# A change to a kernel

A Trainium2 kernel in raw Bass. Each change is traced through the code before it is run; then its result is given, and at the end why.

## The inputs

From the reference program:

~~~python
kernel_name = 'mk_flamingo_gated_d4_seqx_r8_7754f0'
~~~

The reference program's inputs, by name, type and shape:

~~~text
x: float32 [8, 56, 256]
ctx_2048: float32 [8, 1500, 256]
itok_BxS_0_1023: int32 [8, 56]
mask_BxS2_bk0: bool [8, 1500]
mask_BxSxS2_ff0: float32 [8, 56, 1500]
g_xattn: float32 [4]
g_ffn: float32 [4]
L0_xattn_norm_w: float32 [256]
L0_xattn_wq: float32 [256, 256]
L0_xattn_wk: float32 [256, 256]
L0_xattn_wv: float32 [256, 256]
L0_xattn_wo: float32 [256, 256]
L0_xattn_wg: float32 [256, 256]
L0_ffn_gate_w: float32 [16, 256]
L0_ffn_w1: float32 [16, 352, 256]
L0_ffn_w2: float32 [16, 256, 176]
L0_ffn_shared_w1: float32 [704, 256]
L0_ffn_shared_w2: float32 [256, 352]
L1_xattn_W_kvc: float32 [256, 64]
L1_xattn_W_dq: float32 [256, 96]
L1_xattn_W_uq: float32 [96, 2048]
L1_xattn_W_qr: float32 [96, 1024]
L1_xattn_W_uk: float32 [64, 2048]
L1_xattn_W_kr: float32 [64, 64]
L1_xattn_W_uv: float32 [64, 2048]
L1_xattn_W_o: float32 [2048, 256]
L1_ffn_w_router: float32 [256, 16]
L1_ffn_we1: float32 [16, 256, 128]
L1_ffn_we3: float32 [16, 256, 128]
L1_ffn_we2: float32 [16, 128, 256]
L1_ffn_ws1: float32 [256, 512]
L1_ffn_ws3: float32 [256, 512]
L1_ffn_ws2: float32 [512, 256]
L2_xattn_wq: float32 [256, 256]
L2_xattn_bq: float32 [256]
L2_xattn_wk: float32 [256, 256]
L2_xattn_bk: float32 [256]
L2_xattn_wv: float32 [256, 256]
L2_xattn_bv: float32 [256]
L2_xattn_wo: float32 [256, 256]
L2_xattn_bo: float32 [256]
L2_ffn_router_gate: float32 [8, 256]
L2_ffn_expert_gate_up: float32 [8, 256, 256]
L2_ffn_expert_down: float32 [8, 128, 256]
L3_xattn_W_fc: float32 [256, 256]
L3_xattn_b_fc: float32 [256]
L3_xattn_W_q: float32 [256, 256]
L3_xattn_b_q: float32 [256]
L3_xattn_W_k: float32 [256, 256]
L3_xattn_b_k: float32 [256]
L3_xattn_W_v: float32 [256, 256, 1, 1]
L3_xattn_b_v: float32 [256]
L3_ffn_router_w: float32 [256, 8]
L3_ffn_gate_up_w: float32 [8, 256, 256]
L3_ffn_down_w: float32 [8, 128, 256]
L3_ffn_shared_gate_w: float32 [256, 128]
L3_ffn_shared_up_w: float32 [256, 128]
L3_ffn_shared_down_w: float32 [128, 256]
~~~

## The kernel

This version passes the check below. Parts that the changes do not touch are left out, as marked.

~~~python
import numpy as np
from contextlib import ExitStack
import concourse.bass as bass
from concourse import mybir
NSUB = 8
NB, NQ, QP = 8, 56, 64
TT, D, KT = 4, 256, 2
NTOK = NB * QP
NCTX, CH, NCH = 1500, 500, 3
CT, NCT = 125, 12
NH, NP, HD = 16, 8, 16
NEG = -1.0e30
MOE = [dict(I=96, U=36, E=16, K=6, per=2), dict(I=128, U=20, E=16, K=4, per=1),
       dict(I=128, U=8, E=8, K=2, per=1), dict(I=128, U=9, E=8, K=2, per=1)]
MOE_BASE = [0, 36, 56, 64]
LOOK, NW = 8, 9
GT, NG = 8, 7
GW = GT * NW
WB = NQ * NW
GR, NGT = 126, 4
R, QC, HDL = 64, 96, 128
SCALE1 = float(1.0 / np.sqrt(192.0).astype(np.float32))
def flamingo_kernel(nc, A, out):
# ... lines 24 to 27 left out
    with ctx:
        def sb(name, shape, dt=F32):
            return ctx.enter_context(nc.sbuf_tensor(name, shape, dt))
        sems = {}
        def sem(name):
            if name not in sems:
                sems[name] = ctx.enter_context(nc.semaphore(name))
            return sems[name]
# ... lines 36 to 39 left out
        tmp = sb("tmp", [128, TT, D])
        hT = sb("hT", [128, KT, NTOK])
        qT = sb("qT", [128, KT, NTOK])
        oT = sb("oT", [128, KT, NTOK])
        ident = sb("ident", [128, 128])
# ... lines 45 to 52 left out
        lg = sb("lg", [128, 10, TT, 16])
# ... lines 54 to 59 left out
        w3 = w0[:, 0:4]
        gw = sb("gw", [128, 4, KT, 16])
        wu = sb("wu", [128, 4, KT, 2 * 128])
        wd = sb("wd", [128, 4, D])
        ws = sb("ws", [128, 3, 2, KT, D], F32R)
        same_place = ctx.enter_context(ExitStack())
        SUP = same_place.enter_context(nc.sbuf_tensor("SUP", [128, 2, KT, NCTX], F32R))
        C = same_place.enter_context(nc.sbuf_tensor("C", [128, 2, KT, NCTX], F32R))
        K = same_place.enter_context(nc.sbuf_tensor("K", [128, 2, KT, NCTX], F32R))
        Qb = same_place.enter_context(nc.sbuf_tensor("Qb", [128, 2, KT, 8 * QP], F32R))
        same_place.close()
        maskf = same_place.enter_context(nc.sbuf_tensor("maskf", [128, 2, NCTX], F32))
# ... lines 72 to 79 stand in the diff
        qlo = oT
        sup_f = h[:, :, :].rearrange("p t d -> p (t d)")[:, 0:2 * CH].rearrange("p (r n) -> p r n", r=2)
        mx = sb("mx", [128, 4, 4])
        nm = sb("nm", [128, 4])
        rsum = sb("rsum", [128, 2, NP])
        rinv = sb("rinv", [128, 2, NP])
        oTs = sb("oTs", [128, 2, D])
        meanT = sb("meanT", [128, KT, NB])
        segf = sb("segf", [128, NB * NQ])
        seg = qT[:, 0, 0:NB * NQ].bitcast(I32)
# ... lines 90 to 98 left out
        wuqT = kflat[:, 0:1536].rearrange("p (h n) -> p h n", h=16)
        wukT = kflat[:, 1536:2560].rearrange("p (h n) -> p h n", h=16)
        wuvT = kflat[:, 2560:3584].rearrange("p (h n) -> p h n", h=16)
        wqr2 = kflat[0:QC, 3584:4608].rearrange("p (h n) -> p h n", h=16)
        wdq = kflat[:, 4608:4800].rearrange("p (k n) -> p k n", k=2)
        wkvc = kflat[:, 4800:4928].rearrange("p (k n) -> p k n", k=2)
        wkr = kflat[0:R, 4928:5056]
        wstk = kflat[:, 5056:5120]
        blk = kflat[:, 5120:5192]
        jrow = kflat[:, 5192:5201]
        kvm = kflat[:, 5201:5705]
        wo1 = win[:, 6000:10096].rearrange("p (h n) -> p h n", h=16)
        ocT = win[:, 6000:10096].rearrange("p (h n) -> p h n", h=8)
        wcomb = win[0:QC, 10096:12144].rearrange("p (h n) -> p h n", h=16)
# ... lines 113 to 119 left out
        qeff = area[:, 0:8192].rearrange("p (b h q) -> p b h q", b=NB, h=16)
        madd = [area[:, 8192:8192 + WB], sflat[:, 2520:2520 + WB]]
        kvn = [y[0:GW].rearrange("p k n -> p (k n)")[:, 0:896].rearrange("p (g c) -> p g c", g=NG)
               for y in (oT[:, :, :], h[:, :, :])]
        PT1 = qT[0:GW, :, :].rearrange("p k n -> p (k n)")[:, 0:896].rearrange("p (g c) -> p g c", g=NG)
        aflat = acc[:, :, :].rearrange("p t d -> p (t d)")
        kid, valid = aflat[:, 0:504], aflat[:, 504:1008]
        cosq = tmp[:, 0:2, :].rearrange("p t d -> p (t d)")
        sinq = tmp[:, 2:4, :].rearrange("p t d -> p (t d)")
# ... lines 129 to 138 stand in the diff
            return y.rearrange("p (b q) -> p b q", q=QP)[:, :, 0:NQ]
        ATT = {0: 0, 2: 1, 3: 2}
        NPROJ = {0: 12, 2: 12, 3: 18}
        PB = (0, 1, 2, 7)
# ... lines 143 to 145 left out
        def _(pool):
            def split_weights(m, src):
                n = 2 * split_count[0]
                nc.gpsimd.tensor_copy(ws[:, m, 0, :, :], src).then_inc(sem("ws_split"), 1)
                pool.wait_ge(sem("ws_split"), n + 1)
                nc.gpsimd.tensor_tensor(ws[:, m, 1, :, :], src, ws[:, m, 0, :, :].bitcast(F32), ALU.subtract
                                        ).then_inc(sem("ws_split"), 1)
                split_count[0] += 1
            split_count = [0]
            def context_rest(l, b):
                for j in range(4):
                    pool.wait_ge(sem("ctx_hi"), b * 4 + (32 * ATT[l] + j + 1))
                    pool.sem_inc(sem("waits_met"), 1)
                    o, c0 = j // 2, NCTX // 2 * (j % 2)
                    nc.gpsimd.tensor_tensor(C[:, 1, o, c0:c0 + NCTX // 2], ctxT[:, o, c0:c0 + NCTX // 2],
                                            C[:, 0, o, c0:c0 + NCTX // 2].bitcast(F32), ALU.subtract).then_inc(sem("ctx_lo"), 1)
            def support_rest(b):
                for g in range(FIRST):
                    pool.wait_ge(sem("k_lo"), b * 12 + (96 + g + 1))
                    pool.sem_inc(sem("waits_met"), 1)
# ... lines 166 to 184 stand in the diff
            def masks(b, bi):
                by9 = lambda y: y.rearrange("p (t j) -> p t j", j=NW)
                by72 = lambda y: y.rearrange("p (g n) -> p g n", g=NG)
                G_ = nc.gpsimd
                def step(k, ins):
                    ins.then_inc(sem("mask1_step"), 1)
                    pool.wait_ge(sem("mask1_step"), b * 7 + k)
                    pool.sem_inc(sem("waits_met"), 1)
                pool.wait_ge(sem("p1_taken"), b + 1)
                pool.sem_inc(sem("waits_met"), 1)
                step(1, G_.tensor_tensor(by9(kid), segf[:, bass.ds(b * NQ, NQ)].rearrange("p (t o) -> p t o", o=1).broadcast_to([128, NQ, NW]),
                                         jrow.rearrange("p (o j) -> p o j", o=1).broadcast_to([128, NQ, NW]), ALU.subtract))
# ... lines 197 to 203 left out
                G_.tensor_scalar(anyv[:, bi, 1, :], anyv[:, bi, 0, :], -1.0, 1.0, ALU.mult, ALU.add).then_inc(sem("mask1_made"), 1)
            with pool.Fori(0, NB // 2) as i:
                for bi in range(2):
# ... lines 207 to 210 left out
                    pool.sem_inc(sem("waits_met"), 1)
                    for t in range(NGT):
                        pool.indirect_dma_start(out=G[:, bi, t, :], out_offset=None, in_=A["ctxrows"],
# ... lines 214 to 217 left out
            if NSUB > 3:
                pool.wait_ge(sem("sub_done"), 3)
                pool.dma_start(w2, A["w2"]).then_inc(sem("w2_in"), 16)
                nc.gpsimd.memset(maskf[:, :, :], 0.0).then_inc(sem("mask_cleared"), 1)
# ... lines 222 to 241 stand in the diff
                a = ATT[l]
                sp.wait_ge(sem("ctx_lo"), b * 4 + (32 * a + 4))
                sp.sem_inc(sem("waits_met"), 1)
                if l == 0:
                    sp.wait_ge(sem("mean_done"), b * 2 + 2)
                    sp.sem_inc(sem("waits_met"), 1)
                sp.dma_start(ctxT, A["ctxT"][b]).then_inc(sem("ctx_in"), 16)
            sp.wait_ge(sem("x_cleared"), 1)
            for b in range(NB):
                sp.dma_start(x[QP * (b % 2):QP * (b % 2) + NQ, b // 2, :], A["x"][b]).then_inc(sem("x_in"), 16)
            load_context(0, 0)
            for dst, name in ((ident[:, :], "ident"), (turned_ident[:, :], "turned_ident"), (headmask[:, :], "headmask"), (cols[:, :], "cols"),
                              (w2n[:, :, :], "w2n"), (w0[:, :, :, :], "w0"), (gw[:, :, :, :], "gw")):
                sp.dma_start(dst, A[name]).then_inc(sem("const_in"), 16)
            sp.dma_start(tg[:, :], A["gates"].partition_broadcast(128)).then_inc(sem("const_in"), 16)
            sp.dma_start(seg, A["seg"].partition_broadcast(128)).then_inc(sem("const_in"), 16)
            sp.dma_start(gseg[0:GR, :], A["gseg"]).then_inc(sem("const_in"), 16)
            sp.dma_start(gidx[0:GR, 1:3, :], A["gconst"]).then_inc(sem("const_in"), 16)
            for r in range(3):
                sp.dma_start(rows[:, r, :], A["rows"][r].partition_broadcast(128)).then_inc(sem("const_in"), 16)
            def attention_loads(l):
                def load_mask(i, bi):
                    b = i * 2 + bi
                    if l == 0:
                        sp.wait_ge(sem("mask_used"), b + 1)
                        sp.sem_inc(sem("waits_met"), 1)
                        sp.dma_start(maskraw[:, bi, :], A["mask0"][b].partition_broadcast(128)).then_inc(sem(f"mask_in{bi}"), 16)
                    if l == 2:
                        sp.wait_ge(sem("mask_cleared"), 1)
                        sp.wait_ge(sem("mask_used"), b + (8 + 1))
                        sp.sem_inc(sem("waits_met"), 1)
                        for half in range(2):
                            sp.dma_start(maskf[QP * half:QP * half + NQ, bi, :], A["mask2"][b]).then_inc(sem(f"mask_in{bi}"), 16)
# ... lines 275 to 277 left out
                with sp.Fori(1, NB // 2) as i:
                    for bi in range(2):
                        load_context(l, i * 2 + bi)
                        load_mask(i, bi)
# ... lines 282 to 297 stand in the diff
                    for u in range(U - 1):
                        probabilities(u)
# ... lines 300 to 306 stand in the diff
                l = s // 2
# ... lines 308 to 313 stand in the diff
                    mixture_loads(l)
            sp.wait_ge(sem("sub_done"), NSUB)
            for b in range(NB):
                sp.dma_start(out[b], x[QP * (b % 2):QP * (b % 2) + NQ, b // 2, :]).then_inc(sem("stored"), 16)
            sp.wait_ge(sem("stored"), 16 * NB)
        @block.tensor
        def _(pe):
            n_tr = [0]
            def tokens_to_T(src):
                for k in range(KT):
                    for t in range(TT):
# ... lines 325 to 331 left out
                pe.wait_ge(sem("tr_dve"), n)
            def three_passes(out, w, x, k, first, last):
                for j, (wi, xi) in enumerate(((0, 0), (0, 1), (1, 0))):
                    ins = nc.tensor.matmul(out, w(wi, k), x(xi, k), start=first and j == 0, stop=last and j == 2)
                return ins
            def attention(l, part):
# ... lines 338 to 365 left out
                def project_rest(B, before):
                    src = C
                    if l == 3:
                        pe.wait_ge(sem("sup_lo"), B * 6 + 8)
                        features(B, FIRST, 0, SUP, before, PB)
                        src = SUP
# ... lines 372 to 451 left out
                with pe.Fori(0, NB // 2 - 1) as i:
                    batch(i * 2, True)
                    batch(i * 2 + 1, True)
                batch(NB - 2, True)
                batch(NB - 1, False)
            def mixture(l):
                I, U, base, E = MOE[l]["I"], MOE[l]["U"], MOE_BASE[l], MOE[l]["E"]
                wait_T()
                for t in range(TT):
                    for k in range(KT):
                        last = nc.tensor.matmul(P[7][:, 16 * t:16 * t + E], hT[:, k, 128 * t:128 * t + 128],
                                                gw[:, l, k, 0:E], start=k == 0, stop=k == 1)
                last.then_inc(sem("logits"), 1)
                if l == 3:
                    pe.wait_ge(sem("cw_ready"), 4)
# ... lines 467 to 511 stand in the diff
                    last = nc.tensor.matmul(P[hh // 8][0:QC, 64 * (hh % 8):64 * (hh % 8) + 64], wuqT[:, hh, :],
                                            wukT[:, hh, :], start=True, stop=True)
                for hh in range(NH):
                    r, hp = 64 * (hh % 2), hh // 2
                    last = nc.tensor.matmul(P[2 + hp // 2][r:r + 64, D * (hp % 2):D * (hp % 2) + D], wuvT[:, hh, :],
                                            wo1[:, hh, :], start=True, stop=True)
            def window():
                wait_T()
                for k in range(KT):
                    last = nc.tensor.matmul(P[6][0:QC, :], wdq[:, k, :], hT[:, k, :], start=k == 0, stop=k == 1)
# ... lines 522 to 550 left out
                def key_terms(b, bi):
                    pe.wait_ge(sem("kv_sb"), b + 1)
                    nc.tensor.matmul(P[1][:, 0:WB], wkr, keff[bi][0:R, :], start=True, stop=True).then_inc(sem("kr_psum"), 1)
# ... lines 554 to 557 left out
                def rotate(b):
                    pe.wait_ge(sem("prod_sb"), b + 1)
                    nc.tensor.matmul(P[0][64:128, 0:WB], wstk, prod, start=True, stop=True).then_inc(sem("krs_psum"), 1)
# ... lines 561 to 615 left out
            for s in range(NSUB):
                l = s // 2
                if s % 2 == 0 and l in ATT:
                    if l:
                        pe.wait_ge(sem("acc_done"), MOE_BASE[l] + 2)
# ... lines 621 to 633 left out
                src = hT
                if l == 3:
# ... lines 636 to 643 left out
                    src = oT
# ... lines 645 to 677 left out
        def _(act):
            n_tr = [0]
            def transposed(dst, scale=1.0):
                n_tr[0] += 1
                act.wait_ge(sem("tr_psum"), n_tr[0])
                nc.scalar.activation(dst[:, 0, :], P[6][:, :], ACT.Copy, scale=scale).then_inc(sem("tr_act"), 1)
            def root(dst, src, n):
                act.wait_ge(sem("var_ready"), n)
                nc.scalar.activation(dst, src, ACT.Sqrt).then_inc(sem("std_ready"), 1)
# ... lines 687 to 694 left out
            def attention(l, part):
# ... lines 696 to 699 left out
                def leads(B, g, banks=PB):
                    for o in range(KT):
                        for c in range(NCH):
                            act.wait_ge(sem("proj_done"), B * NPROJ[l] + (pd + g + 1))
                            src = P[banks[g % len(banks)]][:, 0:CH]
# ... lines 705 to 707 left out
                            elif l == 0:
                                nc.scalar.activation(K[:, 0, o, CH * c:CH * c + CH], src, ACT.Copy).then_inc(sem("k_hi"), 1)
# ... lines 710 to 752 left out
                with act.Fori(0, NB // 2 - 1) as i:
# ... lines 754 to 757 left out
            def mixture(l):
                I, U, base = MOE[l]["I"], MOE[l]["U"], MOE_BASE[l]
                act.wait_ge(sem("lg_ready"), l + 1)
                if l < 3:
# ... lines 762 to 776 stand in the diff
                nc.scalar.activation(mkv[0:R, :], P[7][0:R, 0:NB], ACT.Copy, scale=1.0 / NCTX)
                for j in range(2):
                    last = nc.scalar.activation(wcomb[:, 8 * j:8 * j + 8, 0:R],
                                                P[j][0:QC, :].rearrange("p (h n) -> p h n", h=8), ACT.Copy)
                last.then_inc(sem("pre1_act"), 1)
                for hh in range(NH):
                    act.wait_ge(sem("qh_psum"), hh + 1)
                    nc.scalar.activation(qeff[0:64, :, hh, :], P[hh % 4][0:64, :].rearrange("p (b q) -> p b q", b=NB),
                                         ACT.Copy).then_inc(sem("qn_taken"), 1)
                act.wait_ge(sem("qr_taken"), NH)
                def take_rows(b, bi):
                    act.wait_ge(sem("g_turned"), b + (2 + 1))
                    nc.scalar.activation(gT[:, 0, :], P[0][:, 0:WB], ACT.Copy)
                    nc.scalar.activation(csT, P[2][:, 0:WB], ACT.Copy).then_inc(sem("g_act"), 1)
                def take_queries(b, bi):
                    nc.scalar.activation(qb1[bi], qeff[:, bass.ds(b, 1), :, :].rearrange("p b h q -> p q (b h)"),
                                         ACT.Copy).then_inc(sem("qb1_sb"), 1)
                def take_keys(b, bi):
                    act.wait_ge(sem("kvn_psum"), b + 1)
                    src = P[2][0:GW, 0:NG * R].rearrange("p (g n) -> p g n", g=NG)
# ... lines 797 to 799 left out
                    nc.scalar.activation(keff[bi][64:128, :], P[0][64:128, 0:WB], ACT.Copy).then_inc(sem("keff_sb"), 1)
                def batch(i, bi, more):
# ... lines 802 to 805 left out
                    nc.scalar.activation(P1, P1, ACT.Exp, scale=SCALE1).then_inc(sem("e1_sb"), 1)
# ... lines 807 to 826 left out
            for s in range(NSUB):
# ... lines 828 to 832 left out
                    attention(l, "first")
                root(sm[:, 1, :], sm[:, 0, :], nr)
                if s == 0:
                    nr += 1
# ... lines 837 to 842 stand in the diff
                    continue
                if l == 1:
                    window()
                    continue
# ... lines 847 to 860 left out
        def _(dve):
            steps, n_tr, n_root, signals = [0], [0], [0], [0]
            V = nc.vector
            def step(ins):
                steps[0] += 1
                ins.then_inc(sem("dve_step"), 1)
                dve.wait_ge(sem("dve_step"), steps[0])
            def signal(name, n=1):
                signals[0] += 1
                V.memset(flags[:, signals[0]:signals[0] + 1], 0.0).then_inc(sem(name), n)
            def wide(col, n):
                return col.rearrange("p (t o) -> p t o", o=1).broadcast_to([128, TT, n])
            def transposed(dst, scale=None):
                n_tr[0] += 1
                dve.wait_ge(sem("tr_psum"), n_tr[0])
                if scale is None:
                    V.tensor_copy(dst[:, 1, :], P[7][:, :]).then_inc(sem("tr_dve"), 1)
                else:
                    V.tensor_scalar(dst[:, 1, :], P[7][:, :], scale, None, ALU.mult).then_inc(sem("tr_dve"), 1)
            def inverse_root():
                n_root[0] += 1
                V.tensor_scalar(sm[:, 0, :], sm[:, 0, :], 1.0, None, ALU.mult).then_inc(sem("var_ready"), 1)
# ... lines 883 to 903 left out
            def residual(g, y):
                V.scalar_tensor_tensor(x[:, :, :].rearrange("p t d -> p (t d)"), y, tg[:, g:g + 1],
                                       x[:, :, :].rearrange("p t d -> p (t d)"), ALU.mult, ALU.add
                                       ).then_inc(sem("sub_done"), 1)
                dve.wait_ge(sem("sub_done"), (2 * g + 1) if g < 4 else 2 * (g - 4) + 2)
            def attention(l, part):
# ... lines 910 to 913 left out
                def queries(B):
                    for e, src in enumerate((qT, qlo)):
                        for k in range(KT):
                            V.tensor_tensor(Qb[:, e, k, :].rearrange("p (e q) -> p e q", e=8),
                                            src[:, k, bass.ds(B * QP, QP)].rearrange("p (o q) -> p o q", o=1).broadcast_to([128, 8, QP]),
                                            headmask[:, :].rearrange("p (e o) -> p e o", o=1).broadcast_to([128, 8, QP]),
                                            ALU.mult).then_inc(sem("qb_ready"), 1)
                def rests(B, g, banks=PB):
                    for o in range(KT):
                        for c in range(NCH):
                            dve.wait_ge(sem("k_hi"), B * pa + (na + g + 1))
                            src = P[banks[g % len(banks)]][:, 0:CH]
                            lead, rest = (K[:, e, o, CH * c:CH * c + CH] for e in range(2))
# ... lines 927 to 952 left out
                def maxima(n, B, bi, p):
                    r = p % 4
                    dve.wait_ge(sem("t_done"), n * 3 + 9)
                    for c in range(NCH):
                        dve.wait_ge(sem("s_done"), n * 3 + (c + 1))
                        dve.sem_inc(sem("waits_met"), 1)
# ... lines 959 to 968 left out
                def turned(n, p):
                    dve.wait_ge(sem("pv_done"), n + 1)
                    dve.wait_ge(sem("t_done"), n * 3 + (12 + 2))
                    V.tensor_copy(real(PT[0:CT, p % 2, 1, :]), real(P[TURN[1]][0:CT, :])).then_inc(sem("pt_dve"), 1)
                def normalise(B, i, bi):
# ... lines 974 to 979 left out
                    for e in range(2):
                        src = P[5][QP * e:QP * e + QP, 0:D].rearrange("q (p c) -> q p c", c=32)[:, :, HD * e:HD * e + HD]
                        dst = onat[QP * bi:QP * bi + QP, bass.ds(i, 1), :].rearrange("q o (p c) -> q (o p) c", c=32)[:, :, HD * e:HD * e + HD]
# ... lines 983 to 1021 left out
                with dve.Fori(0, NB // 2 - 1) as i:
# ... lines 1023 to 1027 left out
            def routing(l):
                E, K, U, per = (MOE[l][k] for k in ("E", "K", "U", "per"))
                def L(j):
                    return lg[:, j, :, 0:E]
                def s4(j):
                    return sm[:, j, :]
                dve.wait_ge(sem("logits"), l + 1)
                src = P[7][:, 0:64].rearrange("p (t e) -> p t e", t=TT)[:, :, 0:E]
                if l < 3:
                    step(V.tensor_reduce(s4(8), src, AX.X, ALU.max))
                    V.tensor_tensor(L(1), src, wide(s4(8), E), ALU.subtract).then_inc(sem("lg_ready"), 1)
                    dve.wait_ge(sem("lg_exp"), l + 1)
                    step(V.tensor_reduce(s4(9), L(2), AX.X, ALU.add))
                    step(V.reciprocal(s4(10), s4(9)))
                    step(V.tensor_tensor(L(0), L(2), wide(s4(10), E), ALU.mult))
                else:
                    step(V.tensor_copy(L(0), src))
                    signal("lg_ready")
                for t in range(TT):
                    step(V.max(top8[:, t, :], lg[:, 0, t, 0:E]))
                step(V.tensor_tensor(L(3), L(0), top8[:, :, K - 1:K].broadcast_to([128, TT, E]), ALU.is_gt))
                step(V.tensor_tensor(L(4), L(0), top8[:, :, K - 1:K].broadcast_to([128, TT, E]), ALU.is_equal))
                step(V.tensor_reduce(s4(11), L(3), AX.X, ALU.add))
                step(V.tensor_scalar(s4(12), s4(11), -1.0, float(K), ALU.mult, ALU.add))
                step(V.memset(lg[:, 8, :, :], 1.0))
                for t in range(TT):
                    step(V.tensor_tensor_scan(lg[:, 5, t, 0:E], lg[:, 8, t, 0:E], lg[:, 4, t, 0:E], 0.0, ALU.mult, ALU.add))
                step(V.tensor_tensor(L(6), L(5), wide(s4(12), E), ALU.is_le))
                step(V.tensor_tensor(L(6), L(6), L(4), ALU.mult))
                step(V.tensor_tensor(L(6), L(6), L(3), ALU.add))
                if l == 3:
                    dve.wait_ge(sem("lg_exp"), 4)
                    V.tensor_tensor(L(9), L(6), L(2), ALU.mult).then_inc(sem("cw_ready"), 1)
                    step(V.memset(cw[:, :, :], 1.0))
                    dve.wait_ge(sem("prT_psum"), 1)
                    V.tensor_copy(qT[0:8, 0, :], P[6][0:8, :]).then_inc(sem("prT_sb"), 1)
                    return
                step(V.tensor_tensor(L(9), L(6), L(0), ALU.mult))
                if l in (1, 2):
                    step(V.tensor_reduce(s4(13), L(9), AX.X, ALU.add))
                    step(V.reciprocal(s4(14), s4(13)))
                    step(V.tensor_tensor(L(9), L(9), wide(s4(14), E), ALU.mult))
                    if l == 1:
                        step(V.tensor_scalar(L(9), L(9), K / (K + 1.0), None, ALU.mult))
                step(V.memset(cw[:, :, :], 1.0 / (K + 1.0) if l == 1 else 1.0))
                for r in range(per):
                    dst = cw[:, :, 0:per * E].rearrange("p t (e r) -> p t e r", r=per)[:, :, :, r]
                    last = V.tensor_copy(dst, L(9))
                last.then_inc(sem("cw_ready"), 1)
# ... lines 1077 to 1098 stand in the diff
                    dve.wait_ge(sem("acc_done"), u + (base + 2))
                    for t in range(TT):
# ... lines 1101 to 1126 stand in the diff
                step(V.tensor_copy(segf[:, :], seg))
                step(V.tensor_copy(gidx[0:GR, 0, :], gseg[0:GR, :]))
                step(V.tensor_tensor(gidx[0:GR, 0, :], gidx[0:GR, 0, :], gidx[0:GR, 1, :], ALU.subtract))
                step(V.tensor_scalar(gidx[0:GR, 0, :], gidx[0:GR, 0, :], 0.0, NCTX - 1.0, ALU.max, ALU.min))
# ... lines 1131 to 1133 left out
            def window():
# ... lines 1135 to 1137 left out
                V.memset(ocT[:, :, :].rearrange("p h (b q) -> p h b q", q=QP)[:, :, :, NQ:QP], 0.0).then_inc(sem("pre1_dve"), 1)
                for hh in range(NH):
                    dve.wait_ge(sem("qh_psum"), hh + 1)
                    dst = qeff[64:128, :, hh, :]
# ... lines 1142 to 1144 left out
                    V.tensor_tensor(dst, dst, b8(rope2[64:128, :]), ALU.add).then_inc(sem("qr_taken"), 1)
# ... lines 1146 to 1150 left out
                def compressed_keys(b, bi):
                    dve.wait_ge(sem("kv_psum"), b + 1)
                    dve.wait_ge(sem("mask1_made"), b + 1)
                    V.tensor_tensor(by9(kvm)[0:R], by9(P[0][0:R, 0:WB]), anyv[0:R, bi, 0, :].rearrange("p (t o) -> p t o", o=1).broadcast_to([R, NQ, NW]),
                                    ALU.mult).then_inc(sem("kvm_made"), 1)
                    dve.wait_ge(sem("kvm_made"), b + 1)
                    V.scalar_tensor_tensor(by9(keff[bi])[0:R], anyv[0:R, bi, 1, :].rearrange("p (t o) -> p t o", o=1).broadcast_to([R, NQ, NW]),
                                           mkv[0:R, bass.ds(b, 1)], by9(kvm)[0:R], ALU.mult, ALU.add).then_inc(sem("kv_sb"), 1)
                def rotations(b):
                    dve.wait_ge(sem("kr_psum"), b + 1)
                    dve.wait_ge(sem("g_act"), b + 1)
                    V.tensor_tensor(prod, P[1][:, 0:WB], csT, ALU.mult).then_inc(sem("prod_sb"), 1)
                def batch(i, bi, more):
# ... lines 1164 to 1171 left out
                    V.tensor_tensor(by72(P1), by72(P1), bc(sm1[:, 0, :]), ALU.subtract).then_inc(sem("s1_sb"), 1)
# ... lines 1173 to 1177 left out
                    V.tensor_tensor(by72(P1), by72(P1), bc(sm1[:, 2, :]), ALU.mult).then_inc(sem("p1_sb"), 1)
# ... lines 1179 to 1182 left out
                    for e in range(2):
                        for j, m in ((0, 4), (1, 3)):
                            src = P[6 + j][64 * e:64 * e + 64, 0:128 * m].rearrange("p (t h x) -> p h t x", h=8, x=2)[:, :, :, e]
# ... lines 1186 to 1202 left out
            signal("t_done", 12)
            signal("pv_done", 2)
            signal("ctx_lo", 4)
            signal("mean_done", 2)
            signal("sup_lo", 2)
            signal("g_turned", 2)
            signal("mask_used", 2)
            signal("down_done", 4)
            signal("act_ready", 2)
            signal("acc_done", 2)
            signal("pt_act", 2)
# ... lines 1214 to 1220 stand in the diff
            dve.wait_ge(sem("w2T_psum"), 1)
            for m in range(2):
                step(V.tensor_copy(w2T[:, 2 * m:2 * m + 2, :].rearrange("p k d -> p (k d)"), P[6 + m][:, :]))
            dve.wait_ge(sem("x_in"), 16 * NB)
            for s in range(NSUB):
                l = s // 2
                layer_norm()
                if s == 0:
                    for t in range(TT):
                        step(V.tensor_tensor_reduce(tmp[:, t, :], h[:, t, :], h[:, t, :], 1.0, 0.0, ALU.mult, ALU.add,
# ... lines 1231 to 1290 left out
def _consts():
# ... lines 1292 to 1295 left out
    half = R // 2
# ... lines 1297 to 1314 left out
def kernel(**inputs):
# ... lines 1316 to 1340 left out
    gate = [a["L0_ffn_gate_w"].T, a["L1_ffn_w_router"], a["L2_ffn_router_gate"].T, a["L3_ffn_router_w"]]
# ... lines 1342 to 1355 left out
    def ups(gate_w, up_w):
# ... lines 1357 to 1378 left out
    A = {k[3:]: nc.dram_tensor(k, w.shape, mybir.dt.from_np(w.dtype), kind="ExternalInput").ap()
         for k, w in arrays.items()}
    A["prT"] = nc.dram_tensor("prT", (8, NTOK), mybir.dt.float32, kind="Internal").ap()
# ... lines 1382 to 1385 left out
~~~

## The check

Each version is built for the chip and then run in the instruction-level simulator with its race detector on. The run must end, and the outputs must be finite and agree with the reference within bounds. A version can fail by a data race, a semaphore race, a deadlock, NaN or inf, wrong values, a read of memory that it has not written, or a refusal by the build. The simulator fills memory that was never written with NaN and refuses most reads of bytes that still belong to an earlier tile.

## Change 1, to the kernel above

~~~diff
--- before.py
+++ after.py
@@ -72,8 +72,17 @@
         maskraw = same_place.enter_context(nc.sbuf_tensor("maskraw", [128, 2, NCTX // 4], I32))
         same_place.close()
         win = sb("win", [128, 3 * 2 * KT * NCTX + 2 * KT * 8 * QP])
+        same_place.enter_context(nc.sbuf_tensor("below_mixture", [128, KT * NCTX], F32))
+        mix = lambda name, shape, dt: same_place.enter_context(nc.sbuf_tensor(name, shape, dt))
+        hs = mix("hs", [128, 2, KT, NB * NQ], F32R)
+        act_b = mix("act_b", [128, 2, 2, NTOK], F32R)
+        wus = mix("wus", [128, 2, 2, KT, 2 * 128], F32R)
+        wds = mix("wds", [128, 2, 2, D], F32R)
+        sg = mix("sg", [128, 2, NB * NQ], F32)
+        pb = mix("pb", [128, 2, NB * NQ], F32)
+        same_place.close()
+        area = sb("area", [128, KT * NCTX + 2 * NCTX + 2 * NCH * 512])
         v = sb("v", [128, NCT, D])
-        area = sb("area", [128, KT * NCTX + 2 * NCTX + 2 * NCH * 512])
         ctxT = area[:, 0:KT * NCTX].rearrange("p (k n) -> p k n", k=KT)
         Sb = area[:, 2 * NCTX:4 * NCTX].rearrange("p (r n) -> p r n", r=2)
         PT = area[:, 4 * NCTX:].rearrange("p (r g n) -> p r g n", r=2, g=NCH)
@@ -129,10 +138,7 @@
         rope2 = h[:, 0:2, :].rearrange("p t d -> p (t d)")
         tflat = tmp[:, :, :].rearrange("p t d -> p (t d)")
         keff = [tflat[:, WB * j:WB * j + WB] for j in range(2)]
-        sg = Sb[:, 0, 0:1024].rearrange("p (k n) -> p k n", k=2)
-        act_b = Sb[:, 1, 0:1024].rearrange("p (k n) -> p k n", k=2)
-        pb = PT[:, 0, 0:2, :]
-        xin = area[:, 4 * NCTX + 1024:4 * NCTX + 3072].rearrange("p (a k n) -> p a k n", a=2, k=2)
+        upb = tmp[:, 0:2, :].rearrange("p t d -> p (t d)")[:, 0:NB * NQ]
         P = [ctx.enter_context(nc.psum_tensor(f"P{i}", [128, 512], F32)) for i in range(8)]
         block = ctx.enter_context(nc.Block())
         def real(y):
@@ -166,19 +172,36 @@
                     o, c = g // NCH, g % NCH
                     nc.gpsimd.tensor_tensor(SUP[:, 1, o, CH * c:CH * c + CH], sup_f[:, g % 2, :],
                                             SUP[:, 0, o, CH * c:CH * c + CH].bitcast(F32), ALU.subtract).then_inc(sem("sup_lo"), 1)
+            def split_units(l):
+                I, U, base = MOE[l]["I"], MOE[l]["U"], MOE_BASE[l]
+                def part(n, lead, rest, src, done):
+                    nc.gpsimd.tensor_copy(lead, src).then_inc(sem("unit_step"), 1)
+                    pool.wait_ge(sem("unit_step"), n)
+                    pool.sem_inc(sem("waits_met"), 1)
+                    nc.gpsimd.tensor_tensor(rest, src, lead.bitcast(F32), ALU.subtract).then_inc(sem(done), 1)
+                def unit(q, u, i):
+                    k = q % 2
+                    pool.wait_ge(sem(f"w_in{q}"), i * 32 + 32 * (base // 4 + 1))
+                    pool.wait_ge(sem("gu_done"), u * 2 + (2 * base + 2))
+                    pool.sem_inc(sem("waits_met"), 1)
+                    part(u * 2 + (2 * base + 1), wus[:, k, 0, :, 0:2 * I], wus[:, k, 1, :, 0:2 * I], wu[:, q, :, 0:2 * I], "up_split")
+                    pool.wait_ge(sem("down_done"), u + (base + 3))
+                    pool.sem_inc(sem("waits_met"), 1)
+                    part(u * 2 + (2 * base + 2), wds[0:I, k, 0, :], wds[0:I, k, 1, :], wd[0:I, q, :], "down_split")
+                pool.wait_ge(sem("sub_done"), 2 * l + 1)
+                with pool.Fori(0, U // 4) as i:
+                    for q in range(4):
+                        unit(q, i * 4 + q, i)
+                if U % 4:
+                    unit(0, U - 1, U // 4)
             pool.wait_ge(sem("const_in"), 16 * 14)
             split_weights(0, w0[:, 1])
             split_weights(1, w0[:, 2])
             context_rest(0, 0)
             with pool.Fori(1, NB) as b:
                 context_rest(0, b)
-            pool.wait_ge(sem("sub_done"), 1)
-            for dst, name in ((wuqT, "wuqT"), (wukT, "wukT"), (wuvT, "wuvT"), (wqr2, "wqr2"), (wdq, "wdq"),
-                              (wkvc, "wkvc"), (wkr, "wkr"), (wstk, "wstk"), (blk, "blk"), (wo1, "wo1"),
-                              (wcomb[:, :, 64:128], "wqr"), (cosq[64:128, :], "cosq"), (sinq[64:128, :], "sinq")):
-                pool.dma_start(dst, A[name]).then_inc(sem("w1_in"), 16)
-            pool.dma_start(w3, A["w3"]).then_inc(sem("w1_in"), 16)
-            pool.dma_start(jrow, A["jrow"].partition_broadcast(128)).then_inc(sem("w1_in"), 16)
+            if NSUB > 1:
+                split_units(0)
             pool.wait_ge(sem("rows_ready"), 1)
             pool.wait_ge(sem("w1_in"), 16 * 15)
             pool.wait_ge(sem("sub_done"), 2)
@@ -222,20 +245,27 @@
                 pool.wait_ge(sem("w2_in"), 16)
                 split_weights(0, w2[:, 0])
                 split_weights(1, w2[:, 1])
+                if NSUB > 4:
+                    context_rest(2, 0)
+                split_units(1)
             if NSUB > 4:
-                context_rest(2, 0)
                 with pool.Fori(1, NB) as b:
                     context_rest(2, b)
+            if NSUB > 5:
+                pool.wait_ge(sem("sub_done"), 5)
+                if NSUB > 6:
+                    split_weights(2, w3[:, 0])
+                    split_weights(0, w3[:, 2])
+                    split_weights(1, w3[:, 3])
+                    context_rest(3, 0)
+                split_units(2)
             if NSUB > 6:
-                pool.wait_ge(sem("sub_done"), 5)
-                split_weights(2, w3[:, 0])
-                split_weights(0, w3[:, 2])
-                split_weights(1, w3[:, 3])
-                context_rest(3, 0)
                 support_rest(0)
                 with pool.Fori(1, NB) as b:
                     context_rest(3, b)
                     support_rest(b)
+            if NSUB > 7:
+                split_units(3)
         @block.sync
         def _(sp):
             def load_context(l, b):
@@ -282,16 +312,25 @@
             def mixture_loads(l):
                 I, U, base = MOE[l]["I"], MOE[l]["U"], MOE_BASE[l]
                 def unit(q, u):
-                    sp.wait_ge(sem("down_done"), u + (base + 1))
+                    sp.wait_ge(sem("down_split"), u + (base + 1))
                     sp.sem_inc(sem("waits_met"), 1)
                     sp.dma_start(wu[:, q, :, 0:2 * I], A[f"up{l}"][u]).then_inc(sem(f"w_in{q}"), 16)
                     sp.dma_start(wd[0:I, q, :], A[f"down{l}"][u]).then_inc(sem(f"w_in{q}"), 16)
                 def probabilities(u):
-                    sp.wait_ge(sem("xin_ready"), u + 1)
-                    sp.dma_start(pb[:, u % 2, :], A["prT"][u].partition_broadcast(128)).then_inc(sem(f"pb_in{u % 2}"), 16)
+                    sp.wait_ge(sem("pb_used"), u + 1)
+                    sp.dma_start(pb[:, u % 2, :].rearrange("p (b q) -> p b q", q=NQ),
+                                 A["prT"][u].rearrange("(b q) -> b q", q=QP)[:, 0:NQ].partition_broadcast(128)
+                                 ).then_inc(sem(f"pb_in{u % 2}"), 16)
+                for q in range(4):
+                    unit(q, q)
+                if l == 0:
+                    for dst, name in ((wuqT, "wuqT"), (wukT, "wukT"), (wuvT, "wuvT"), (wqr2, "wqr2"), (wdq, "wdq"),
+                                      (wkvc, "wkvc"), (wkr, "wkr"), (wstk, "wstk"), (blk, "blk"), (wo1, "wo1"),
+                                      (wcomb[:, :, 64:128], "wqr"), (cosq[64:128, :], "cosq"), (sinq[64:128, :], "sinq")):
+                        sp.dma_start(dst, A[name]).then_inc(sem("w1_in"), 16)
+                    sp.dma_start(w3, A["w3"]).then_inc(sem("w1_in"), 16)
+                    sp.dma_start(jrow, A["jrow"].partition_broadcast(128)).then_inc(sem("w1_in"), 16)
                 if l == 3:
-                    for u in range(4):
-                        unit(u, u)
                     sp.wait_ge(sem("prT_sb"), 1)
                     sp.dma_start(A["prT"], qT[0:8, 0, :]).then_inc(sem("prT_out"), 16)
                     sp.wait_ge(sem("prT_out"), 16)
@@ -300,7 +339,7 @@
                         if 2 <= u < U - 2:
                             unit((u + 2) % 4, u + 2)
                     return
-                with sp.Fori(0, U // 4) as i:
+                with sp.Fori(1, U // 4) as i:
                     for q in range(4):
                         unit(q, i * 4 + q)
             for s in range(NSUB):
@@ -308,6 +347,8 @@
                 if s % 2 == 0 and l in ATT:
                     attention_loads(l)
                 elif s % 2:
+                    if l == 0:
+                        sp.wait_ge(sem("sub_done"), 1)
                     if s + 1 < NSUB and l + 1 in ATT:
                         sp.wait_ge(sem("sub_done"), 2 * l + 1)
                         load_context(l + 1, 0)
@@ -467,45 +508,39 @@
                     for t in range(TT):
                         last = nc.tensor.transpose(P[6][0:8, 128 * t:128 * t + 128], lg[:, 9, t, 0:8], ident[:, :])
                     last.then_inc(sem("prT_psum"), 1)
-                def up(q, u, i, xin_used):
-                    k = q % 2
-                    pe.wait_ge(sem(f"w_in{q}"), i * 32 + 32 * (base // 4 + 1))
-                    pe.wait_ge(sem("act_ready"), u + (base + 1))
-                    if xin_used:
-                        pe.wait_ge(sem("xin_ready"), u + 3)
-                    rhs = xin[:, k] if xin_used else hT
+                pe.wait_ge(sem("hs_ready"), 2 * l + 2)
+                def up(k, u):
+                    pe.wait_ge(sem("up_split"), u + (base + 1))
+                    pe.wait_ge(sem("gu_taken"), u + (base + 1))
                     for half in range(2):
                         for kk in range(KT):
-                            last = nc.tensor.matmul(P[k + 2 * half][0:I, 0:NB * NQ], wu[:, q, kk, I * half:I * half + I],
-                                                    real(rhs[:, kk, :]), start=kk == 0, stop=kk == 1)
+                            last = three_passes(P[k + 2 * half][0:I, 0:NB * NQ],
+                                                lambda wi, kk: wus[:, k, wi, kk, I * half:I * half + I],
+                                                lambda xi, kk: hs[:, xi, kk, :], kk, kk == 0, kk == 1)
                         last.then_inc(sem("gu_done"), 1)
-                def down(q, u):
-                    k = q % 2
+                def down(k, u):
                     pe.wait_ge(sem("act_ready"), u + (base + 3))
+                    pe.wait_ge(sem("down_split"), u + (base + 5))
                     pe.wait_ge(sem("acc_done"), u + (base + 1))
                     for t in range(TT):
-                        last = nc.tensor.matmul(P[4 + 2 * k + t // 2][:, D * (t % 2):D * (t % 2) + D],
-                                                act_b[0:I, k, 128 * t:128 * t + 128], wd[0:I, q, :],
-                                                start=True, stop=True)
+                        last = three_passes(P[4 + 2 * k + t // 2][:, D * (t % 2):D * (t % 2) + D],
+                                            lambda ai, t: act_b[0:I, k, ai, 128 * t:128 * t + 128],
+                                            lambda wi, t: wds[0:I, k, wi, :], t, True, True)
                     last.then_inc(sem("down_done"), 1)
-                if l == 3:
-                    up(0, 0, 0, True)
-                    for u in range(1, U):
-                        up(u % 4, u, u // 4, u < U - 1)
-                        down((u - 1) % 4, u - 1)
-                    down((U - 1) % 4, U - 1)
-                    return
-                up(0, 0, 0, False)
-                with pe.Fori(0, U // 4 - 1) as i:
-                    for q in range(4):
-                        up((q + 1) % 4, i * 4 + (q + 1), i + (q + 1) // 4, False)
-                        down(q, i * 4 + q)
-                for q in range(4):
-                    if q < 3:
-                        up(q + 1, U - 3 + q, U // 4 - 1, False)
-                    down(q, U - 4 + q)
+                up(0, 0)
+                if U > 12:
+                    with pe.Fori(0, U // 2 - 1) as i:
+                        up(1, i * 2 + 1)
+                        down(0, i * 2)
+                        up(0, i * 2 + 2)
+                        down(1, i * 2 + 1)
+                for u in range(U - 2 if U > 12 else 0, U):
+                    if u + 1 < U:
+                        up((u + 1) % 2, u + 1)
+                    down(u % 2, u)
             def absorbed_weights():
                 pe.wait_ge(sem("act_ready"), MOE_BASE[1] + 2)
+                pe.wait_ge(sem("w1_in"), 16 * 15)
                 pe.wait_ge(sem("acc_done"), MOE_BASE[1] + 1)
                 pe.wait_ge(sem("w1_in"), 16 * 15)
                 for hh in range(NH):
@@ -762,15 +797,29 @@
                     nc.scalar.activation(lg[:, 2, :, :], lg[:, 1, :, :], ACT.Exp).then_inc(sem("lg_exp"), 1)
                 else:
                     nc.scalar.activation(lg[:, 2, :, 0:8], lg[:, 0, :, 0:8], ACT.Sigmoid).then_inc(sem("lg_exp"), 1)
-                def unit(k, u):
-                    act.wait_ge(sem("gu_done"), u * 2 + (2 * base + 1))
+                def silu(k, u):
                     act.wait_ge(sem("act_ready"), u + (base + 1))
-                    nc.scalar.activation(sg[0:I, k, 0:NB * NQ], P[k][0:I, 0:NB * NQ], ACT.Silu).then_inc(sem("silu_done"), 1)
-                with act.Fori(0, U // 2) as i:
-                    unit(0, i * 2)
-                    unit(1, i * 2 + 1)
-                if U % 2:
-                    unit(0, U - 1)
+                    if l == 3 and u < U - 1:
+                        act.wait_ge(sem("gate_scaled"), u + 1)
+                        src = sg[0:I, k, :]
+                    else:
+                        act.wait_ge(sem("gu_done"), u * 2 + (2 * base + 5))
+                        src = P[k][0:I, 0:NB * NQ]
+                    nc.scalar.activation(sg[0:I, k, :], src, ACT.Silu).then_inc(sem("silu_done"), 1)
+                def lead(k, u):
+                    act.wait_ge(sem("down_done"), u + (base + 3))
+                    act.wait_ge(sem("gu_taken"), u + (base + 3))
+                    nc.scalar.activation(real(act_b[0:I, k, 0, :]), sg[0:I, k, :].rearrange("p (b q) -> p b q", q=NQ), ACT.Copy
+                                         ).then_inc(sem("act_hi"), 1)
+                if U > 12:
+                    with act.Fori(0, U // 2) as i:
+                        for k in range(2):
+                            silu(k, i * 2 + k)
+                            lead(k, i * 2 + k)
+                else:
+                    for u in range(U):
+                        silu(u % 2, u)
+                        lead(u % 2, u)
             def window():
                 act.wait_ge(sem("pre1_psum"), 1)
                 nc.scalar.activation(qcT, P[6][0:QC, :], ACT.Copy)
@@ -837,6 +886,8 @@
                     root(sm[:, 1, :], sm[:, 0, :], nr)
                 transposed(hT, cols[:, 0:1] if s == 0 else 1.0)
                 if s % 2:
+                    nc.scalar.activation(hs[:, 0, 0, :].rearrange("p (b q) -> p b q", q=NQ), real(P[6][:, :]), ACT.Copy
+                                         ).then_inc(sem("hs_lead"), 1)
                     if s + 1 < NSUB and l + 1 in ATT:
                         first_context(l + 1)
                     mixture(l)
@@ -1077,22 +1128,37 @@
                 dve.wait_ge(sem("cw_ready"), l + 1)
             def mixture(l):
                 I, U, base = MOE[l]["I"], MOE[l]["U"], MOE_BASE[l]
+                by_batch = lambda y: y.rearrange("p (b q) -> p b q", q=NQ)
+                step(V.tensor_copy(by_batch(hs[:, 0, 1, :]), real(P[7][:, :])))
+                V.tensor_tensor(by_batch(hs[:, 1, 1, :]), real(P[7][:, :]), by_batch(hs[:, 0, 1, :].bitcast(F32)), ALU.subtract
+                                ).then_inc(sem("hs_ready"), 1)
+                dve.wait_ge(sem("hs_lead"), l + 1)
+                V.tensor_tensor(by_batch(hs[:, 1, 0, :]), real(P[6][:, :]), by_batch(hs[:, 0, 0, :].bitcast(F32)), ALU.subtract
+                                ).then_inc(sem("hs_ready"), 1)
                 V.memset(acc[:, :, :], 0.0)
                 for k in range(2):
-                    last = V.memset(act_b[:, k, :].rearrange("p (b q) -> p b q", q=QP)[:, :, NQ:QP], 0.0)
+                    for e in range(2):
+                        last = V.memset(act_b[:, k, e, :].rearrange("p (b q) -> p b q", q=QP)[:, :, NQ:QP].bitcast(F32), 0.0)
                 step(last)
                 routing(l)
-                def scaled_inputs(u):
-                    k = u % 2
+                def scale(k, u):
                     dve.wait_ge(sem(f"pb_in{k}"), 16 * (u // 2 + 1))
-                    V.tensor_tensor(xin[:, k], hT[:, :, :], pb[:, k, :].rearrange("p (o n) -> p o n", o=1).broadcast_to([128, KT, NTOK]),
-                                    ALU.mult).then_inc(sem("xin_ready"), 1)
-                def gate(k, u):
+                    dve.wait_ge(sem("gu_done"), u * 2 + (2 * base + 6))
+                    dve.wait_ge(sem("act_ready"), u + (base + 1))
+                    V.tensor_tensor(sg[0:I, k, :], P[k][0:I, 0:NB * NQ], pb[:, k, :], ALU.mult).then_inc(sem("gate_scaled"), 1)
+                    V.tensor_tensor(upb, P[2 + k][0:I, 0:NB * NQ], pb[:, k, :], ALU.mult).then_inc(sem("pb_used"), 1)
+                    dve.wait_ge(sem("pb_used"), u + 3)
+                def activate(k, u):
+                    if l == 3 and u < U - 1:
+                        scale(k, u)
+                        ups = upb
+                    else:
+                        dve.wait_ge(sem("gu_done"), u * 2 + (2 * base + 6))
+                        ups = P[2 + k][0:I, 0:NB * NQ]
                     dve.wait_ge(sem("silu_done"), u + (base + 1))
-                    dve.wait_ge(sem("gu_done"), u * 2 + (2 * base + 2))
-                    dve.wait_ge(sem("down_done"), u + (base + 3))
-                    by_batch = lambda y: y.rearrange("p (b q) -> p b q", q=NQ)
-                    V.tensor_tensor(real(act_b[0:I, k, :]), by_batch(sg[0:I, k, 0:NB * NQ]), by_batch(P[2 + k][0:I, 0:NB * NQ]), ALU.mult
+                    V.tensor_tensor(sg[0:I, k, :], sg[0:I, k, :], ups, ALU.mult).then_inc(sem("gu_taken"), 1)
+                    dve.wait_ge(sem("act_hi"), u + (base + 1))
+                    V.tensor_tensor(real(act_b[0:I, k, 1, :]), by_batch(sg[0:I, k, :]), real(act_b[0:I, k, 0, :].bitcast(F32)), ALU.subtract
                                     ).then_inc(sem("act_ready"), 1)
                 def accumulate(k, u):
                     dve.wait_ge(sem("down_done"), u + (base + 5))
@@ -1101,26 +1167,17 @@
                         last = V.scalar_tensor_tensor(acc[:, t, :], P[4 + 2 * k + t // 2][:, D * (t % 2):D * (t % 2) + D],
                                                       cw[:, t, bass.ds(u, 1)], acc[:, t, :], ALU.mult, ALU.add)
                     last.then_inc(sem("acc_done"), 1)
-                if l == 3:
-                    scaled_inputs(0)
-                    scaled_inputs(1)
-                    gate(0, 0)
-                    for u in range(1, U):
-                        if u < U - 2:
-                            scaled_inputs(u + 1)
-                        gate(u % 2, u)
-                        accumulate((u - 1) % 2, u - 1)
-                    accumulate((U - 1) % 2, U - 1)
-                else:
-                    gate(0, 0)
+                activate(0, 0)
+                if U > 12:
                     with dve.Fori(0, U // 2 - 1) as i:
-                        gate(1, i * 2 + 1)
+                        activate(1, i * 2 + 1)
                         accumulate(0, i * 2)
-                        gate(0, i * 2 + 2)
+                        activate(0, i * 2 + 2)
                         accumulate(1, i * 2 + 1)
-                    gate(1, U - 1)
-                    accumulate(0, U - 2)
-                    accumulate(1, U - 1)
+                for u in range(U - 2 if U > 12 else 0, U):
+                    if u + 1 < U:
+                        activate((u + 1) % 2, u + 1)
+                    accumulate(u % 2, u)
                 dve.wait_ge(sem("acc_done"), base + U + 2)
                 residual(4 + l, acc[:, :, :].rearrange("p t d -> p (t d)"))
             def gather_rows():
@@ -1214,7 +1271,10 @@
             for name in ("pt_dve", "o_taken", "keff_sb"):
                 signal(name)
             signal("p1_taken", 2)
-            signal("xin_ready", 2)
+            signal("pb_used", 2)
+            signal("gu_done", 4)
+            signal("gu_taken", 2)
+            signal("down_split", 4)
             dve.wait_ge(sem("const_in"), 16 * 14)
             gather_rows()
             fake_quantise(w2n).then_inc(sem("w2n_ready"), 1)
~~~

### Trace

1. Hunks in order.
- Allocation: hs, act_b, wus, wds, sg and pb are placed from `below_mixture` upward, sharing bytes with area and v.
- Views: the old sg, act_b, pb and xin go; upb is a view of tmp.
- Pool: split_units is added, using unit_step, up_split, down_split, w_in, gu_done and down_done; the w1 loads leave this queue.
- Sync: unit waits on down_split, probabilities wait on pb_used, four units are unrolled, and the w1 loads arrive here.
- Tensor: three passes per product, with new waits on hs_ready, up_split, gu_taken and down_split; banks P[0..3] for up and P[4..7] for down.
- Scalar: silu and lead; a second read of P[6] into hs, counted by hs_lead.
- Vector: new reads of P[7] and P[6] into hs; scale, activate and loops by U.
- Signals: pb_used 2, gu_done 4, gu_taken 2, down_split 4.

2. Space. The mixture stack in words is 3000 + 1792 + 2048 + 2048 + 1024 + 896 + 896 = 11704. area is 3000 + 3000 + 3072 = 9072 and v is 3072, so the two together are 12144. The stack stays inside area and v, and ctxT at words 0 to 3000 is untouched by it. Total SBUF use does not grow.

3. Could the new tiles hit attention data? split_units starts with `pool.wait_ge(sem("sub_done"), 2 * l + 1)`, after the attention residual. The next attention on the tensor queue waits `acc_done` at MOE_BASE[l] + 2, which with 2 signalled means every earlier unit is accumulated. The printed lines keep the two uses apart.

4. Weight slots. With g = base + u, sync waits down_split ≥ g + 1. With 4 signalled, that is the split of unit g - 4, the previous user of wu[q]. For g = 0..3 it passes at once; for g = 4 it needs 5. Bases 0, 36, 56 and 64 are multiples of 4, so q stays aligned. w_in at layer 3, unit 8 is 2·32 + 32·17 = 608 = 32·19, and 16 earlier units plus 3 make 19. The counts agree.

5. wus and wds slots. Pool waits gu_done ≥ 2g + 2; minus 4, that is both halves of unit g - 2, the last reader of slot k. down_done ≥ g + 3, minus 4, is unit g - 2 as well. unit_step values 2g + 1 and 2g + 2 match one tensor_copy per part. Two slots are reused correctly, including unit 8 on k = 0.

6. Does the ring block? For unit 0 the order is up 0, up 1, down 0, up 2. Pool's split 2 needs gu_done 6 (up 0) and then down_done 5 (down 0). down 0 needs act_ready 3 and down_split 5, both from unit 0. Scalar's lead(0) needs down_done 3, already 4, and gu_taken 3 from `V.tensor_tensor(sg...)`. Vector then waits act_hi 1. Each wait points backward. For U = 36 the tensor loop covers ups 1..34, the tail does up 35 and downs 34 and 35, and vector's loop matches. For U = 8 and U = 9 everything is unrolled. No cycle appears.

7. Moved w1 loads. Pool now reaches `pool.wait_ge(sem("w1_in"), 16 * 15)` after split_units(0). Sync waits sub_done 1, issues four units that pass at once, and then the 13 loads plus w3 and jrow, which is 15. The tensor queue also gains a w1_in wait. The old sub_done 1 guard is kept on the new queue.

8. scale writes sg after act_ready g + 1 and upb after `dve.wait_ge(sem("act_hi"), u + (base + 1))` of the previous unit, which scalar's lead raises after its gu_taken wait; silu waits gate_scaled u + 1. pb[u % 2] is refilled only after pb_used u + 1, which is unit u - 2. These orders hold.

9. The hs reads of PSUM. The vector transposed() does `V.tensor_copy(dst[:, 1, :], P[7][:, :]).then_inc(sem("tr_dve"), 1)`. mixture(l) then reads the same bank twice more: `step(V.tensor_copy(by_batch(hs[:, 0, 1, :]), real(P[7][:, :])))` and `V.tensor_tensor(by_batch(hs[:, 1, 1, :]), real(P[7][:, :]), ...)`. Who writes P[7] next? The tensor mixture does, unchanged: `wait_T()` and then `nc.tensor.matmul(P[7][:, 16 * t:16 * t + E], hT..., gw...)`. The printed end of that wait is `pe.wait_ge(sem("tr_dve"), n)`.

10. Does anything hold the logits back until hs is made? tr_dve counts the copy before the new reads, not the reads themselves. The first tensor wait on vector's new work is `pe.wait_ge(sem("hs_ready"), 2 * l + 2)`, and it stands after the logits and their `then_inc(sem("logits"), 1)`. The left-out part of the transpose wait is unchanged and precedes these reads, and vector's hs reads increment only dve_step and hs_ready. No printed wait on the tensor queue covers them in time.

11. First trip, s = 1, l = 0. Vector's transposed copy raises tr_dve, and vector starts reading all 128 partitions of P[7], two passes of 448 elements. Once tr_act is also in, the tensor queue writes columns 0 to 15 of P[7] with start=True, then up to column 63. real() takes columns 0..55 of each block of 64, so columns 0..55 are in both footprints. Different engines, one bank, all quadrants, one side writing: on the Trainium skill's PSUM page this is a bank collision, which the hardware does not arbitrate, and separate engines are ordered only by semaphores. The suspicion stands.

12. P[6] by comparison. Scalar's hs read and vector's subtraction use P[6]. The next printed writer in layer 3 is the prT transpose, behind cw_ready 4, which vector raises after waiting hs_lead. In the other layers it is down with k = 1, behind act_ready of unit 1, which comes later than routing. That bank is covered.

13. Remaining places. The signal count grows by three; the width of flags is in left-out lines. act_b padding is zeroed through a bitcast before routing, and lead and rest write only the real columns. The F32R outputs follow the K and ws pattern.

14. Weighing. The unordered P[7] access exists on every schedule at the first mixture, before any wrong value could reach the outputs: the logits could also replace columns that hs should hold. The other exchanges close by counts. The forecast is a data race between the logits matmul and vector's hs reads of P[7].

Verdict before the run: it fails with a data race (chance of passing: 5 in 100).

### Result

The version failed with a data race.

~~~text
PsumBankConflict: PSUM bank conflict (core 0): PE WRITE(P7) and the earlier DVE READ(P7) both use PSUM bank 7, partitions 0-31, and nothing orders them: the earlier instruction is DVE instruction #801 and engine PE is only synchronized with DVE instructions through #800.
Prior Instruction I-12867 : DVE TensorCopy out=[dt.float32r@hs_set+448:[[1792, 128], [1, 448]]] in=[dt.float32@P7_set:[[512, 128], [64, 8], [1, 56]]]  update:S[dve_step]++1
Current Instruction I-3640 :  PE Matmult wait:S[tr_dve]>=3 out=[dt.float32@P7_set:[[512, 128], [1, 16]]] in=[dt.float32@gw_set:[[128, 128], [1, 16]], dt.float32@hT_set:[[1024, 128], [1, 128]]] start_tensor_calc=True stop_tensor_calc=False tile_size=(128, 128) tile_position=(0, 0) 
~~~

## Trying a fix

Steps 9 to 11 found this fault: `Matmult wait:S[tr_dve]>=3` writes P7 while DVE #801, the `hs` copy from P7, is known to PE only through #800. The existing `hs_ready` wait at `2 * l + 2` must precede the logits, covering both vector reads there and on P[6].

~~~diff
--- before.py
+++ after.py
@@ -499,4 +499,5 @@
                 I, U, base, E = MOE[l]["I"], MOE[l]["U"], MOE_BASE[l], MOE[l]["E"]
                 wait_T()
+                pe.wait_ge(sem("hs_ready"), 2 * l + 2)
                 for t in range(TT):
                     for k in range(KT):
@@ -509,5 +510,4 @@
                         last = nc.tensor.transpose(P[6][0:8, 128 * t:128 * t + 128], lg[:, 9, t, 0:8], ident[:, :])
                     last.then_inc(sem("prT_psum"), 1)
-                pe.wait_ge(sem("hs_ready"), 2 * l + 2)
                 def up(k, u):
                     pe.wait_ge(sem("up_split"), u + (base + 1))
~~~

Vector increments `hs_ready` twice per mixture, after its last P[7] read and after its P[6] read, so `2 * l + 2` orders both before the logits. Neither increment needs the logits: the second waits only on `hs_lead`, raised before scalar enters `mixture(l)`. No cycle and no count changes. The main risk is a second fault hidden until now, in the aliases of `area` and `v` or in left-out lines; the printed slot counts close, so passing is more likely than not. Chance of passing: 66 in 100.

The patched version passed the check.

The patched version passed, so in the simulator the moved `hs_ready` wait orders the added P[7] reads before the logits; it was not run on a chip. This cures the fault and keeps the whole change. It also holds the logits behind the vector read of P[6], giving up that overlap. For P[7] alone `2 * l + 1` would do there, with the wait at `2 * l + 2` kept before the `up` products.

## Why change 1 failed

Before the change the logits used P[7] too, but the printed vector reader there was the copy in `transposed`, which `tr_dve` counts. The added reads come after that increment.

The deciding rule is in the message and on the Trainium skill's PSUM page: two engines on one bank and quadrant need a semaphore between them. A chip could raise `PSUM_COLLISION` and return wrong reads, or overwrite P[7] before `hs` is made.

The trace in hindsight. Steps 9 to 11 decided it, and they hold. One side remark is false: step 6 says that for U = 8 and U = 9 everything is unrolled. That holds for the tensor, scalar and vector queues, but `split_units` keeps `pool.Fori(0, U // 4)` and, for U = 8, sync keeps `sp.Fori(1, U // 4)`.

Recounts hold: 11704 words against 12144, 608 = 32·19, 15 loads, ups 1 to 34 in the loop.

Step 10 relied on the left-out head of the transpose wait; the message settles that. The width of `flags` in step 13 stays in left-out lines, but the patched version makes the same number of signals and passed. Apart from that remark in step 6, steps 3 to 8 agree with that pass in the simulator; the failing run itself does not test them.

To carry over. When a change adds another read of a PSUM bank after the instruction whose semaphore frees it, check that the next access by another engine to that bank and quadrant, a write or a read, is ordered, directly or through other waits, behind an increment that covers the added read.
